# A change to a kernel

A Trainium2 kernel in raw Bass. Each change is traced through the code before it is run; then its result is given, and at the end why.

## The inputs

The reference program's inputs, by name, type and shape:

~~~text
x: float32 [8, 512, 256]
ctx_1024: float32 [8, 512, 256]
L0_attn_Wk: float32 [128, 256]
L0_attn_bk: float32 [128]
L0_attn_Wv: float32 [128, 256]
L0_attn_bv: float32 [128]
L0_attn_Wq: float32 [128, 256]
L0_attn_bq: float32 [128]
L0_attn_Wo: float32 [256, 128]
L0_attn_bo: float32 [256]
L0_xattn_w_q: float32 [256, 256]
L0_xattn_b_q: float32 [256]
L0_xattn_w_k: float32 [256, 256]
L0_xattn_b_k: float32 [256]
L0_xattn_w_v: float32 [256, 256]
L0_xattn_b_v: float32 [256]
L0_xattn_w_o: float32 [256, 256]
L0_xattn_b_o: float32 [256]
L0_ffn_W_qkv: float32 [256, 768]
L0_ffn_b_qkv: float32 [768]
L0_ffn_W_gate: float32 [256, 8]
L0_ffn_b_gate: float32 [8]
L0_ffn_W_experts: float32 [8, 256, 256]
L0_ffn_b_experts: float32 [8, 256]
~~~

## The kernel

This version passes the check below. Parts that the changes do not touch are left out, as marked.

~~~python
from contextlib import ExitStack
import concourse.bass as bass
from concourse import mybir
F32 = mybir.dt.float32
I32 = mybir.dt.int32
F32R = mybir.dt.float32r
ALU = mybir.AluOpType
ACT = mybir.ActivationFunctionType
AX_X = mybir.AxisListType.X
P = 128
B, T, D = 8, 512, 256
DC = D // P
TB = T // P
MEM = 128
H, HD = 16, 16
G, HG = 4, 4
E = 8
TERMS = 3
ROWS = TERMS * HD
VW = HD + 4
SHIFT = 2
SIDES = 2
PAIRS = H // SIDES
HALF = PAIRS // DC
RING = 3
Q_PART = (0, 0, 1)
K_PART = (0, 1, 0)
EPS = 1e-5
DECAY, RATE = 0.99, 0.01
A_AT = [0, 512, 896, 1152]
PHASES = [("C", 0)] + [ph for n in range(B - 1) for ph in (("C", n + 1), ("S", n))] + [("S", B - 1)]
PHASE = {ph: p for p, ph in enumerate(PHASES)}
SLOTS = G * TB
MAX_LEAD = 6
GROUPS = G * len(PHASES)
LIN_FIRST = {"q1": (-23, 0), "k1": (-23, 1), "v1": (-22, 0), "s0": (-22, 1), "s1": (-21, 0), "s23": (-21, 1),
             "o1": (-20, 0), "y01": (-19, 0), "y23": (-19, 1), "kc0": (-18, 0), "cv0": (-18, 0), "x0": (-17, 1),
             "x1": (-16, 0), "cv1": (-16, 1), "qc0": (-15, 0), "kc1": (-15, 1), "qc1": (-14, 0),
             "stats01": (-19, 1), "stats23": (-18, 0), "root": (-18, 0), "apply": (-18, 0),
             "x_bias": (-21, 0), "x1_bias": (-17, 0), "load_xT": (-21, 1), "load_x": (-16, 0), "load_ctx": (-13, 0)}
LIN_SECOND = {"q1": (-6, 1), "k1": (-5, 1), "v1": (-4, 1), "s0": (-3, 0), "s1": (-2, 0), "s23": (-1, 0),
              "o1": (-1, 1), "y01": (1, 0), "y23": (2, 0), "kc0": (2, 1), "x0": (5, 0), "x1": (6, 0), "qc0": (6, 1),
              "cv0": (7, 1), "cv1": (8, 1), "kc1": (10, 1), "qc1": (11, 1),
              "stats01": (2, 0), "stats23": (3, 0), "root": (3, 1), "apply": (4, 0),
              "x_bias": (-4, 0), "x1_bias": (23, 0), "load_xT": (-3, 0), "load_x": (5, 0), "load_ctx": (13, 0)}
LIN = {"q1": (-36, 1), "k1": (-35, 1), "v1": (-34, 1), "s0": (-29, 0), "s1": (-28, 0), "s23": (-25, 0),
       "o1": (-24, 1), "y01": (-21, 0), "y23": (-20, 0), "x0": (-17, 0), "x1": (-16, 0), "kc0": (-14, 1),
       "qc0": (-13, 1), "cv0": (-9, 1), "cv1": (-8, 1), "kc1": (-6, 1), "qc1": (-5, 1),
       "stats01": (-20, 0), "stats23": (-19, 0), "root": (-19, 1), "apply": (-18, 0),
       "x_bias": (-27, 0), "x1_bias": (7, 0), "load_xT": (-33, 0), "load_x": (-17, 0), "load_ctx": (-1, 0)}
MID_LONG = {"hT0": (19, 0), "hT1": (20, 0), "cy0": (20, 1), "cy1": (21, 1), "x2T0": (27, 0), "x2T1": (28, 0),
            "gate": (30, 0), "combT": (32, 0), "be0": (34, 0), "be1": (38, 0), "k3c0": (34, 1), "q3c0": (35, 1),
            "v3a": (38, 1), "v3b": (39, 1), "k3c1": (42, 1), "q3c1": (43, 1),
            "stats01": (21, 1), "stats23": (22, 1), "root": (23, 0), "apply": (23, 1),
            "g_exp": (31, 0), "choose": (31, 1)}
MID_SHORT = {"hT0": (17, 1), "hT1": (18, 0), "cy0": (18, 1), "cy1": (19, 0), "x2T0": (21, 0), "x2T1": (21, 1),
             "k3c0": (22, 0), "q3c0": (22, 1), "gate": (23, 0), "k3c1": (26, 1), "q3c1": (27, 1), "v3a": (28, 1),
             "v3b": (29, 1), "combT": (30, 0), "be0": (31, 0), "be1": (32, 0),
             "stats01": (19, 0), "stats23": (19, 1), "root": (20, 0), "apply": (20, 1),
             "g_exp": (24, 0), "choose": (24, 1)}
MOE_LONG = [(s, 1) for s in (31, 32, 33, 36, 37, 41, 44, 45, 46, 47, 48, 49, 54)] + [(55, 0), (56, 0), (57, 1)]
MOE_FIRST = [(24, 0), (25, 0), (25, 1), (26, 0), (30, 1), (31, 1), (32, 1), (33, 0), (33, 1), (34, 0), (38, 0),
             (38, 1), (39, 0), (40, 0), (41, 1), (42, 0)]
MOE_LAST_BUT_ONE = [(s, 1) for s in (31, 32, 33, 36, 37, 40, 41)] + [(44, 0)] + \
                   [(s, 1) for s in (44, 45, 46, 47, 48, 49, 51, 52)]
MOE_LAST = [(25, 1)] + [(s, 1) for s in range(30, 45)]
MOE_ENTRIES = TB * E // 2 + 2
UNITS_LIN = ("q1", "k1", "v1", "s0", "s1", "s23", "o1", "y01", "y23", "x0", "x1", "kc0", "qc0", "cv0", "cv1", "kc1", "qc1")
UNITS_MID = ("hT0", "hT1", "cy0", "cy1", "x2T0", "x2T1", "k3c0", "q3c0", "gate", "k3c1", "q3c1", "v3a", "v3b",
             "combT", "be0", "be1")
FIRST_HALF, LAST_HALF = 2 * -23, 2 * (SLOTS * len(PHASES) + 8)
def start_of(kind, n):
    return SLOTS * PHASE[kind, n]
def lin_table(n):
    return LIN_FIRST if n == 0 else LIN_SECOND if n == 1 else LIN
def lin_at(task, n):
    slot, half = lin_table(n)[task]
    return 2 * (slot + (start_of("C", n) if n >= 2 else 0)) + half
def mid_at(task, n):
    slot, half = (MID_SHORT if n in (0, B - 1) else MID_LONG)[task]
    return 2 * (slot + start_of("C", n)) + half
def moe_at(n, k):
    table = MOE_FIRST if n == 0 else MOE_LAST if n == B - 1 else MOE_LAST_BUT_ONE if n == B - 2 else MOE_LONG
    slot, half = table[k]
    return 2 * (slot + start_of("C", n)) + half
def plan_units():
    halves = {t: [] for t in range(FIRST_HALF, LAST_HALF + 1)}
    for g in range(GROUPS):
        halves[2 * (4 * g - 2)].append(("shift", g))
    for g in range(GROUPS):
        halves[2 * (4 * g + 5)].append(("heads", g))
    for n in range(B):
        for k in range(TB * E // 2):
            halves[moe_at(n, k)].append((f"moe{k}", n))
    for n in range(B):
        for task in UNITS_MID:
            halves[mid_at(task, n)].append((task, n))
    for n in range(B):
        for task in UNITS_LIN:
# ... lines 100 to 102 left out
UNITS = plan_units()
ORDER = [unit for t in sorted(UNITS) for unit in UNITS[t]]
PLACE = {unit: u for u, unit in enumerate(ORDER)}
SPLITS = ("kc0", "kc1", "qc0", "qc1", "k3c0", "k3c1", "q3c0", "q3c1")
def own_signal(task):
    return task in SPLITS or task in ("be0", "be1", "shift", "heads", "gate") or task.startswith("moe")
TAKEN = {unit: sum(not own_signal(ORDER[v][0]) for v in range(u % 2, u + 1, 2)) for u, unit in enumerate(ORDER)}
ENTRY = {}
for unit in ORDER:
    if unit[0].startswith("moe") or unit[0] in ("be0", "be1"):
        ENTRY[unit] = MOE_ENTRIES * unit[1] + sum(1 for other in ENTRY if other[1] == unit[1])
def plan_others():
    halves = {e: {t: [] for t in range(FIRST_HALF, LAST_HALF + 1)} for e in ("dve", "pool", "act", "sp")}
    for n in range(B):
        for task in ("stats01", "stats23", "root", "apply"):
            halves["dve"][lin_at(task, n)].append((task, 0, n))
            halves["dve"][mid_at(task, n)].append((task, 1, n))
        end = 2 * (start_of("S", n) + SLOTS)
        for task, t in (("sum", 4), ("stats01", 5), ("stats23", 5), ("root", 6), ("apply", 7)):
            halves["dve"][end + t].append((task, 2, n))
        halves["dve"][mid_at("choose", n)].append(("choose", 1, n))
        halves["act"][mid_at("g_exp", n)].append(("g_exp", n))
        halves["pool"][lin_at("x_bias", n)].append(("x_bias", n))
        halves["pool"][lin_at("x1_bias", n)].append(("x1_bias", n))
        for c in range(DC):
            halves["pool"][mid_at(f"x2T{c}", n) + 2].append((f"x2_low{c}", n))
        if n + 1 < B:
            for task in ("load_xT", "load_x", "load_ctx"):
                halves["sp"][lin_at(task, n)].append((task, n + 1))
        halves["sp"][end + 14].append(("out", n))
        for c in range(DC):
            for layer, at, names in (("C", lin_at, ("kc", "qc")), ("S", mid_at, ("k3c", "q3c"))):
                for kind, name in zip("kq", names):
                    halves["sp"][at(f"{name}{c}", n) + 1].append(("stack_" + kind, 2 * PHASE[layer, n] + c))
    for (task, n), k in ENTRY.items():
        t = mid_at(task, n) if task in ("be0", "be1") else moe_at(n, int(task[3:]))
        halves["pool"][t + 1].append((task, n))
    for g in range(GROUPS):
        halves["act"][2 * (4 * g + 4) + 1].append(("oT", g))
        halves["sp"][2 * (4 * g - 2) + 1].insert(0, ("shift", g))
    return halves
OTHERS = plan_others()
EARLY = ("wq1", "wk1", "wv1", "bq1", "bk1", "bv1", "decay", "wo1", "bo1", "ident")
# ... lines 146 to 148 left out
def decoder(nc, x, xT, ctxT, w, out):
    with ExitStack() as ctx:
        def sb(name, shape, dt=F32):
            return ctx.enter_context(nc.sbuf_tensor(name, shape, dt))
        def sem(name):
            return ctx.enter_context(nc.semaphore(name))
        W = {name: sb("w_" + name, list(ap.shape)) for name, ap in w.items() if name != "we"}
# ... lines 156 to 158 left out
        x_s = sb("x_s", [P, TB, D])
# ... lines 160 to 165 left out
        v1 = lin[:, 1280:1280 + TB * MEM].rearrange("p (n m) -> p n m", n=TB)
        headsT = lin[:, 0:DC * T].rearrange("p (c t) -> p c t", c=DC)
        o1T = sb("o1T", [P, T])
        combT = o1T[0:E, :]
        x1 = sb("x1", [P, TB, D])
        x1b = sb("x1b", [P, TB, D])
        x2 = sb("x2", [P, 2, TB, D])
        x2T = sb("x2T", [P, DC, T])
# ... lines 174 to 179 left out
        oT = sb("oT", [P, T])
        heads = sb("heads", [P, TB, D])
# ... lines 182 to 185 left out
        stats = sb("stats", [P, 3, TB, 6])
        mv = sb("mv", [P, 3, TB, 2])
        var = sb("var", [P, 3, TB])
        seed = sb("seed", [P, 3, TB], I32)
        rstd_i = sb("rstd_i", [P, 3, TB], I32)
        rstd = sb("rstd", [P, 3, 3, TB])
        newton = sb("newton", [P, 3, 2, TB])
        g_l = sb("g_l", [P, TB, E])
        g_m = sb("g_m", [P, TB])
        g_e = sb("g_e", [P, TB, E])
# ... lines 196 to 205 left out
        sc = ctx.enter_context(nc.psum_tensor("sc", [P, SIDES, 512], F32))
        mx = ctx.enter_context(nc.psum_tensor("mx", [P, 3, 512], F32))
        ms = ctx.enter_context(nc.psum_tensor("ms", [P, 2, 512], F32))
        op = ctx.enter_context(nc.psum_tensor("op", [P, 512], F32))
        w_in, w_late, we_in = sem("w_in"), sem("w_late"), sem("we_in")
        scaled, we_cut, fills = sem("scaled"), sem("we_cut"), sem("fills")
        x_in, xT_in, ctx_in, y_out = sem("x_in"), sem("xT_in"), sem("ctx_in"), sem("y_out")
# ... lines 213 to 217 left out
        score, exp_out, pv, oT_out = sem("score"), sem("exp_out"), sem("pv"), sem("oT_out")
# ... lines 219 to 221 left out
        rs, heads_out = sem("rs"), sem("heads_out")
        res_out = [sem(f"res_out{k}") for k in range(3)]
        ln_step = [sem(f"ln_step{k}") for k in range(3)]
        ln_out = [sem(f"ln_out{k}") for k in range(3)]
        xb_out, x1b_out, x2_low = sem("xb_out"), sem("x1b_out"), sem("x2_low")
        g_step, g_exp = sem("g_step"), sem("g_exp")
        moe_out, acc = sem("moe_out"), sem("acc")
        LN_STEPS = 4 + 4 + 3 + 9
        G_STEPS = 12
        LATE = tuple(n for n in w if n not in EARLY and n != "we")
        block = ctx.enter_context(nc.Block())
        def unit_bank(unit):
            return ms[:, PLACE[unit] % 2, :]
        def wait_unit(eng, *unit):
            eng.wait_ge(ms_t[PLACE[unit] % 2], PLACE[unit] // 2 + 1)
        def wait_unit_out(eng, task, n):
            if task in SPLITS:
# ... lines 239 to 254 left out
        def _(sp):
            def load(name, n):
                if name == "load_xT":
                    if n >= 1:
                        wait_unit(sp, "v1", n - 1)
                    sp.dma_start(xT_s[:], xT[n:n + 1].rearrange("o (c p) t -> p (o c) t", p=P)).then_inc(xT_in, 16)
                elif name == "load_x":
                    if n >= 1:
                        sp.wait_ge(ln_out[0], TB * n)
                    sp.dma_start(x_s[:], x[n:n + 1].rearrange("o (n p) d -> p (o n) d", p=P)).then_inc(x_in, 16)
                else:
                    if n >= 1:
                        wait_unit(sp, "kc1", n - 1)
                        wait_unit(sp, "cv1", n - 1)
                    sp.dma_start(ctxT_s[:], ctxT[n:n + 1].rearrange("o (c p) t -> p (o c) t", p=P)).then_inc(ctx_in, 16)
            def stack(name, e):
                dst, which = (ks, K_PART) if name == "k" else (qs, Q_PART)
                sp.wait_ge(part_low[name], e + 1)
                if e >= RING:
                    sp.wait_ge(score, 2 * 8 * (e - RING + 1))
                    sp.wait_ge(max_t, 32 * (e - RING + 1))
                for side in range(SIDES):
                    for r in range(TERMS):
                        at = 64 * side + HD * r
                        sp.dma_start(dst[at:at + HD, e % RING, :, :],
                                     part[name][64 * side:64 * side + 64, which[r], :]).then_inc(stack_in[name], 16)
            def shift(g):
                sp.wait_ge(shift_out, g + 1)
                wide = HG // SIDES
                first = wide * (g % 2)
                for side in range(SIDES):
                    at = 64 * side + ROWS
                    rows = SHIFT * wide * TB
                    sp.dma_start(qs[at:at + SHIFT, stack_of(g) % RING, first:first + wide, :]
                                 .rearrange("a h (n t) -> a (h n) t", n=TB),
                                 shift_r[rows * side:rows * side + rows, g % 2, :]).then_inc(shift_in[g % 2], 16)
            def output(n):
                sp.wait_ge(ln_out[2], TB * (n + 1))
                sp.dma_start(out[n:n + 1].rearrange("o (n p) d -> p (o n) d", p=P), x2[:, n % 2, :, :]).then_inc(y_out, 16)
            sp.dma_start(W["wq1"][:], w["wq1"]).then_inc(w_in, 16)
            load("load_xT", 0)
            sp.dma_start(W["wk1"][:], w["wk1"]).then_inc(w_in, 16)
            load("load_x", 0)
            load("load_ctx", 0)
            for name in LATE:
                sp.dma_start(W[name][:], w[name]).then_inc(w_late, 16)
            for c in range(DC):
                sp.dma_start(we_stage[c], w["we"][:, c, :]).then_inc(we_in, 16)
            for t in range(FIRST_HALF, LAST_HALF + 1):
                for task, n in OTHERS["sp"][t]:
                    if task == "shift":
                        shift(n)
                    elif task in ("stack_k", "stack_q"):
                        stack(task[-1], n)
                    elif task == "out":
                        output(n)
                    else:
                        load(task, n)
            sp.wait_ge(y_out, 16 * B)
        @block.tensor
        def _(pe):
# ... lines 316 to 430 left out
            def max_tiles(i):
                g, pair, t, _ = head_tile(i)
                e = stack_of(g)
                if i % 32 == 0:
                    for name in "kq":
                        pe.wait_ge(stack_in[name], 16 * TERMS * SIDES * (e + 1))
                if i >= 2:
                    pe.wait_ge(max_out, i - 1)
                for side in range(SIDES):
                    at = 64 * side
                    mm(mx[:, (i + side) % 3, :], qs[at:at + ROWS, e % RING, 2 * (g % 2) + pair, t * P:t * P + P].bitcast(F32R),
                       ks[at:at + ROWS, e % RING, 2 * (g % 2) + pair, :].bitcast(F32R), True, True).then_inc(max_t, 1)
# ... lines 443 to 455 left out
            def values(s):
                g, kb = s // TB, s % TB
                p = g // G
                pe.wait_ge(exp_out, 2 * s + 2)
                if s % SLOTS == 0:
                    layer, n = PHASES[p]
                    for name in ("cv0", "cv1") if layer == "C" else ("v3a", "v3b"):
                        wait_unit_out(pe, name, n)
                if kb == 0 and g >= 1:
                    pe.wait_ge(oT_out, g)
                for j in range(HG):
                    at = (HG * (g % G) + j) * VW
                    last = mm(op[32 * j:32 * j + 32, :], v2[p % 2][:, kb, at:at + 32],
                              probs[:, (2 * s + j // 2) % 3, j % 2, :], kb == 0, kb == TB - 1)
                last.then_inc(pv, 1)
            pe.wait_ge(w_in, 16 * len(EARLY))
            for t in range(FIRST_HALF, LAST_HALF + 1):
                s, h = t // 2, t % 2
                if ("kc0", 0) in UNITS[t]:
                    pe.wait_ge(w_late, 16 * len(LATE))
                    pe.wait_ge(scaled, 4)
                if 0 <= s < SLOTS * len(PHASES):
                    scores(s, h)
                if 0 <= s + MAX_LEAD < SLOTS * len(PHASES):
                    max_tiles(4 * (s + MAX_LEAD) + 2 * h)
                if h == 0 and 1 <= s <= SLOTS * len(PHASES):
                    if s == 1:
                        pe.wait_ge(fills, 2)
                    values(s - 1)
                for task, n in UNITS[t]:
                    unit(task, n)
        @block.scalar
        def _(act):
            def copy(dst, src, bias=None):
                if bias is None:
                    return nc.scalar.activation(dst, src, ACT.Copy)
                return nc.scalar.activation(dst, src, ACT.Identity, bias=bias, scale=1.0)
            def high(task, n):
                name, c = task[0], int(task[-1])
                e = half_stack(task, n)
                bias = {"kc": W["bk2"], "qc": bq2, "k3": W["bk3"], "q3": bq3}[task[0:2]]
                if e >= 1:
                    act.wait_ge(stack_in[name], 16 * TERMS * SIDES * e)
                wait_unit(act, task, n)
                copy(part[name][:, 0, :].bitcast(F32R), unit_bank((task, n)), bias[:, c:c + 1]).then_inc(part_high[name], 1)
            def take_out(task, n):
# ... lines 502 to 531 left out
                elif task.startswith("moe"):
                    k = ENTRY[task, n]
                    t, pair = int(task[3:]) // (E // 2), int(task[3:]) % (E // 2)
                    wait_unit(act, task, n)
                    act.wait_ge(g_step, G_STEPS * (n + 1))
                    if k >= 2:
                        act.wait_ge(acc, 2 * (k - 1))
                    for j in range(2):
                        e = 2 * pair + j
                        nc.scalar.activation(moe[:, k % 2, j * D:j * D + D], bank[:, j * D:j * D + D], ACT.Copy,
                                             scale=comb[:, t, e:e + 1]).then_inc(moe_out, 1)
            def exps(s, h):
                act.wait_ge(score, 2 * s + h + 1)
                if s - 1 + h >= 1:
                    act.wait_ge(pv, s - 1 + h)
                nc.scalar.activation(probs[:, (2 * s + h) % 3, :, :], sc[:], ACT.Exp).then_inc(exp_out, 1)
            def other(task, n):
                if task == "oT":
                    act.wait_ge(pv, TB * (n + 1))
                    if n >= 1:
                        wait_unit(act, "heads", n - 1)
                    copy(oT[:], op[:]).then_inc(oT_out, 1)
                else:
                    act.wait_ge(g_step, G_STEPS * n + 3)
                    nc.scalar.activation(g_e[:], g_l[:], ACT.Exp).then_inc(g_exp, 1)
            for name in EARLY:
                if name not in ("wq1", "wk1"):
                    act.dma_start(W[name][:], w[name]).then_inc(w_in, 16)
            act.wait_ge(w_in, 16 * len(EARLY))
            for t in range(FIRST_HALF, LAST_HALF + 1):
                s, h = t // 2, t % 2
                if t == lin_at("y01", 0):
                    act.wait_ge(w_late, 16 * len(LATE))
                    nc.scalar.mul(bq2[:], W["bq2"][:], HD ** -0.5).then_inc(scaled, 1)
                    nc.scalar.mul(bq3[:], W["bq3"][:], HD ** -0.5).then_inc(scaled, 1)
# ... lines 567 to 569 left out
                if t == 2 * -12:
                    act.wait_ge(we_in, 16 * DC)
                    for c in range(DC):
                        copy(we_part[0][:, c, :].bitcast(F32R), we_stage[c]).then_inc(we_cut, 1)
                if t == 0:
                    act.wait_ge(we_cut, 2 * DC)
                if 0 <= s < SLOTS * len(PHASES):
                    exps(s, h)
                for task, n in UNITS.get(t - 1, []):
                    if task in SPLITS:
                        high(task, n)
                    else:
                        take_out(task, n)
                for task, n in OTHERS["act"][t]:
                    other(task, n)
        @block.vector
        def _(dve):
            def low(task, n):
                name, c = task[0], int(task[-1])
                e = half_stack(task, n)
                bias = {"kc": W["bk2"], "qc": bq2, "k3": W["bk3"], "q3": bq3}[task[0:2]]
                dve.wait_ge(part_high[name], e + 1)
                nc.vector.scalar_tensor_tensor(out=part[name][:, 1, :].bitcast(F32R), in0=unit_bank((task, n)),
                                               scalar=bias[:, c:c + 1], in1=part[name][:, 0, :], op0=ALU.add,
                                               op1=ALU.subtract).then_inc(part_low[name], 1)
            def values_in(dst, task, n, h, bias):
                return nc.vector.tensor_tensor(
                    dst[:, 2 * h:2 * h + 2, 0:H * VW].rearrange("p n (h d) -> p n h d", h=H)[:, :, :, 0:HD],
# ... lines 598 to 665 left out
            def max_tile(i):
# ... lines 667 to 671 left out
                if i % size == size - 1:
# ... lines 673 to 679 left out
                    nc.vector.scalar_tensor_tensor(out=shift_n[:, g % 2, :, 1, :].bitcast(F32R), in0=m, scalar=-1.0,
                                                   in1=shift_n[:, g % 2, :, 0, :], op0=ALU.mult,
                                                   op1=ALU.subtract).then_inc(shift_cut, 1)
            def norm(task, k, n):
                src = (x_s, x1b, x2[:, n % 2])[k]
                step, base = ln_step[k], LN_STEPS * n
                if task in ("stats01", "stats23"):
                    h = int(task == "stats23")
                    if k == 0:
                        wait_unit_out(dve, ("y01", "y23")[h], n)
                    elif k == 1:
                        wait_unit_out(dve, ("cy0", "cy1")[h], n)
                    else:
                        dve.wait_ge(res_out[2], 2 * n + h + 1)
                    for t in (2 * h, 2 * h + 1):
                        nc.vector.bn_stats(stats[:, k, t, :], src[:, t, :]).then_inc(step, 1)
                elif task == "root":
                    for t in range(TB):
                        dve.wait_ge(step, base + TB)
                        nc.vector.bn_aggr(mv[:, k, t, :], stats[:, k, t, :]).then_inc(step, 1)
                    dve.wait_ge(step, base + 8)
                    nc.vector.tensor_scalar(var[:, k, :], mv[:, k, :, 1], EPS, None, ALU.add).then_inc(step, 1)
                    dve.wait_ge(step, base + 9)
                    nc.vector.tensor_scalar(seed[:, k, :], var[:, k, :].bitcast(I32), 1, None, ALU.logical_shift_right) \
                        .then_inc(step, 1)
                    dve.wait_ge(step, base + 10)
                    nc.vector.tensor_scalar(rstd_i[:, k, :], seed[:, k, :], -1.0, float(0x5F3759DF), ALU.mult, ALU.add) \
                        .then_inc(step, 1)
                    guess = rstd_i[:, k, :].bitcast(F32)
                    for i in range(3):
                        m = base + 11 + 3 * i
                        dve.wait_ge(step, m)
                        nc.vector.scalar_tensor_tensor(out=newton[:, k, 0, :], in0=guess, scalar=-0.5, in1=guess,
                                                       op0=ALU.mult, op1=ALU.mult).then_inc(step, 1)
                        dve.wait_ge(step, m + 1)
                        nc.vector.tensor_tensor(newton[:, k, 1, :], newton[:, k, 0, :], var[:, k, :], ALU.mult) \
                            .then_inc(step, 1)
                        dve.wait_ge(step, m + 2)
                        nc.vector.scalar_tensor_tensor(out=rstd[:, k, i, :], in0=newton[:, k, 1, :], scalar=1.5, in1=guess,
                                                       op0=ALU.add, op1=ALU.mult).then_inc(step, 1)
                        guess = rstd[:, k, i, :]
                else:
                    dst = (x1, x2[:, n % 2], x2[:, n % 2])[k]
                    if k == 0 and n >= 1:
                        dve.wait_ge(x1b_out, n)
                    if k == 1 and n == 0:
                        dve.wait_ge(we_cut, 2 * DC)
                    if k == 1 and n >= 2:
                        dve.wait_ge(y_out, 16 * (n - 1))
                    dve.wait_ge(step, base + LN_STEPS)
                    for t in range(TB):
                        nc.vector.tensor_scalar(dst[:, t, :], src[:, t, :], mv[:, k, t, 0:1], rstd[:, k, 2, t:t + 1],
                                                ALU.subtract, ALU.mult).then_inc(ln_out[k], 1)
            def last_sum(n):
                dve.wait_ge(acc, 2 * MOE_ENTRIES * (n + 1))
                dve.wait_ge(heads_out, G * (PHASE["S", n] + 1))
                for h in range(2):
                    nc.vector.tensor_tensor(x2[:, n % 2, 2 * h:2 * h + 2, :], heads[:, 2 * h:2 * h + 2, :],
                                            x2[:, n % 2, 2 * h:2 * h + 2, :], ALU.add).then_inc(res_out[2], 1)
            def choose(n):
                def g_wait(k):
                    dve.wait_ge(g_step, G_STEPS * n + k)
                wide = [P, TB, E]
                dve.wait_ge(g_exp, n + 1)
                nc.vector.tensor_reduce(g_s[:, 0, :], g_e[:], AX_X, ALU.add).then_inc(g_step, 1)
                g_wait(4)
                nc.vector.reciprocal(g_s[:, 1, :], g_s[:, 0, :]).then_inc(g_step, 1)
                g_wait(5)
                nc.vector.tensor_tensor(g_p[:], g_e[:],
                                        g_s[:, 1, :].rearrange("p (n o) -> p n o", o=1).broadcast_to(wide),
                                        ALU.mult).then_inc(g_step, 1)
                g_wait(6)
                mine = g_p[:].rearrange("p n (e o) -> p n e o", o=1).broadcast_to([P, TB, E, E])
                theirs = g_p[:].rearrange("p n (o e) -> p n o e", o=1).broadcast_to([P, TB, E, E])
                nc.vector.tensor_tensor(above[:], theirs, mine, ALU.is_gt).then_inc(g_step, 1)
                nc.vector.tensor_tensor(tied[:], theirs, mine, ALU.is_equal).then_inc(g_step, 1)
                g_wait(8)
                earlier = W["earlier"][:].rearrange("p (o m) -> p o m", o=1).broadcast_to([P, TB, E * E])
                nc.vector.tensor_tensor(tied[:].rearrange("p n e m -> p n (e m)"),
                                        tied[:].rearrange("p n e m -> p n (e m)"), earlier, ALU.mult) \
                    .then_inc(g_step, 1)
                g_wait(9)
                nc.vector.tensor_tensor(above[:], above[:], tied[:], ALU.add).then_inc(g_step, 1)
                g_wait(10)
                nc.vector.tensor_reduce(rank[:], above[:], AX_X, ALU.add).then_inc(g_step, 1)
                g_wait(11)
                if n >= 1:
                    dve.wait_ge(moe_out, 2 * MOE_ENTRIES * n)
                nc.vector.scalar_tensor_tensor(out=comb[:], in0=rank[:], scalar=2.0, in1=g_p[:],
                                               op0=ALU.is_lt, op1=ALU.mult).then_inc(g_step, 1)
            for n in range(2):
                nc.vector.memset(v2[n][:], 1.0).then_inc(fills, 1)
            for side in range(SIDES):
                nc.vector.memset(ks[64 * side + 32:64 * side + 64, :, :, :], 1.0).then_inc(fills, 1)
            dve.wait_ge(w_in, 16 * len(EARLY))
            dve.wait_ge(fills, 4)
            for t in range(FIRST_HALF, LAST_HALF + 1):
                s, h = t // 2, t % 2
                if t == lin_at("kc0", 0) + 1:
                    dve.wait_ge(w_late, 16 * len(LATE))
                if 0 <= s + MAX_LEAD < SLOTS * len(PHASES):
                    for side in range(SIDES):
# ... lines 782 to 784 left out
                for task, k, n in OTHERS["dve"][t]:
                    if task == "choose":
                        choose(n)
                    elif task == "sum":
                        last_sum(n)
                    else:
                        norm(task, k, n)
        @block.gpsimd
        def _(pool):
            def other(task, n):
                if task == "x_bias":
                    pool.wait_ge(x_in, 16 * (n + 1))
                    nc.gpsimd.tensor_tensor(x_s[:], x_s[:],
                                            W["bo1"][:].rearrange("p (o d) -> p o d", o=1).broadcast_to([P, TB, D]),
                                            ALU.add).then_inc(xb_out, 1)
                elif task == "x1_bias":
                    pool.wait_ge(ln_out[0], TB * (n + 1))
                    if n >= 1:
                        pool.wait_ge(ln_out[1], TB * n)
                    nc.gpsimd.tensor_tensor(x1b[:], x1[:],
                                            W["bo2"][:].rearrange("p (o d) -> p o d", o=1).broadcast_to([P, TB, D]),
                                            ALU.add).then_inc(x1b_out, 1)
                elif task in ("x2_low0", "x2_low1"):
                    c = int(task[-1])
                    wait_unit_out(pool, f"x2T{c}", n)
                    nc.gpsimd.tensor_tensor(x2T_part[1][:, c, :].bitcast(F32R), x2T[:, c, :], x2T_part[0][:, c, :],
                                            ALU.subtract).then_inc(x2_low, 1)
                elif task in ("be0", "be1"):
                    k, h = ENTRY[task, n], int(task[2])
                    pool.wait_ge(moe_out, 2 * k + 2)
                    if k >= 1:
                        pool.wait_ge(acc, 2 * k)
                    nc.gpsimd.tensor_tensor(x2[:, n % 2, 2 * h:2 * h + 2, :], x2[:, n % 2, 2 * h:2 * h + 2, :],
                                            moe[:, k % 2, :].rearrange("p (n d) -> p n d", n=2), ALU.add).then_inc(acc, 2)
                else:
                    k, t = ENTRY[task, n], int(task[3:]) // (E // 2)
                    for j in range(2):
                        pool.wait_ge(moe_out, 2 * k + j + 1)
                        if k + j >= 1:
                            pool.wait_ge(acc, 2 * k + j)
                        nc.gpsimd.tensor_tensor(x2[:, n % 2, t, :], x2[:, n % 2, t, :], moe[:, k % 2, j * D:j * D + D],
                                                ALU.add).then_inc(acc, 1)
            pool.wait_ge(w_in, 16 * len(EARLY))
            for t in range(FIRST_HALF, LAST_HALF + 1):
                if t == lin_at("x1_bias", 0):
                    pool.wait_ge(w_late, 16 * len(LATE))
                if t == 2 * -12:
                    for c in range(DC):
                        pool.wait_ge(we_cut, DC + c)
                        nc.gpsimd.tensor_tensor(we_part[1][:, c, :].bitcast(F32R), we_stage[c], we_part[0][:, c, :],
                                                ALU.subtract).then_inc(we_cut, 1)
                for task, n in OTHERS["pool"][t]:
                    other(task, n)
def by_chunk(a):
    return a.reshape(DC, P, -1).transpose(1, 0, 2)
def head_rows(a):
    return a.reshape(DC, H // DC // SIDES, SIDES, HD, -1).transpose(0, 2, 3, 1, 4).reshape(D, -1)
def kernel(**inputs):
# ... lines 843 to 875 left out
    ap = {n: nc.dram_tensor(n, a.shape, F32, kind="ExternalInput").ap() for n, a in arrays.items()}
    out = nc.dram_tensor("out_0", x.shape, F32, kind="ExternalOutput").ap()
# ... lines 878 to 881 left out
~~~

## The check

Each version is built for the chip and then run in the instruction-level simulator with its race detector on. The run must end, and the outputs must be finite and agree with the reference within bounds. A version can fail by a data race, a semaphore race, a deadlock, NaN or inf, wrong values, a read of memory that it has not written, or a refusal by the build. The simulator fills memory that was never written with NaN and refuses most reads of bytes that still belong to an earlier tile.

## Change 1, to the kernel above

~~~diff
--- before.py
+++ after.py
@@ -36,39 +36,43 @@
 LIN_FIRST = {"q1": (-23, 0), "k1": (-23, 1), "v1": (-22, 0), "s0": (-22, 1), "s1": (-21, 0), "s23": (-21, 1),
              "o1": (-20, 0), "y01": (-19, 0), "y23": (-19, 1), "kc0": (-18, 0), "cv0": (-18, 0), "x0": (-17, 1),
              "x1": (-16, 0), "cv1": (-16, 1), "qc0": (-15, 0), "kc1": (-15, 1), "qc1": (-14, 0),
-             "stats01": (-19, 1), "stats23": (-18, 0), "root": (-18, 0), "apply": (-18, 0),
+             "stats01": (-19, 1), "stats23": (-18, 0), "aggr": (-18, 0), "root": (-18, 0), "apply01": (-18, 0),
+             "apply23": (-18, 0),
              "x_bias": (-21, 0), "x1_bias": (-17, 0), "load_xT": (-21, 1), "load_x": (-16, 0), "load_ctx": (-13, 0)}
 LIN_SECOND = {"q1": (-6, 1), "k1": (-5, 1), "v1": (-4, 1), "s0": (-3, 0), "s1": (-2, 0), "s23": (-1, 0),
-              "o1": (-1, 1), "y01": (1, 0), "y23": (2, 0), "kc0": (2, 1), "x0": (5, 0), "x1": (6, 0), "qc0": (6, 1),
+              "o1": (0, 1), "y01": (1, 0), "y23": (2, 0), "kc0": (2, 1), "x0": (5, 0), "x1": (5, 0), "qc0": (6, 1),
               "cv0": (7, 1), "cv1": (8, 1), "kc1": (10, 1), "qc1": (11, 1),
-              "stats01": (2, 0), "stats23": (3, 0), "root": (3, 1), "apply": (4, 0),
-              "x_bias": (-4, 0), "x1_bias": (23, 0), "load_xT": (-3, 0), "load_x": (5, 0), "load_ctx": (13, 0)}
+              "stats01": (2, 0), "stats23": (3, 0), "aggr": (3, 0), "root": (3, 1), "apply01": (4, 0), "apply23": (4, 1),
+              "x_bias": (-4, 0), "x1_bias": (24, 0), "load_xT": (-3, 0), "load_x": (5, 0), "load_ctx": (13, 0)}
 LIN = {"q1": (-36, 1), "k1": (-35, 1), "v1": (-34, 1), "s0": (-29, 0), "s1": (-28, 0), "s23": (-25, 0),
        "o1": (-24, 1), "y01": (-21, 0), "y23": (-20, 0), "x0": (-17, 0), "x1": (-16, 0), "kc0": (-14, 1),
        "qc0": (-13, 1), "cv0": (-9, 1), "cv1": (-8, 1), "kc1": (-6, 1), "qc1": (-5, 1),
-       "stats01": (-20, 0), "stats23": (-19, 0), "root": (-19, 1), "apply": (-18, 0),
-       "x_bias": (-27, 0), "x1_bias": (7, 0), "load_xT": (-33, 0), "load_x": (-17, 0), "load_ctx": (-1, 0)}
-MID_LONG = {"hT0": (19, 0), "hT1": (20, 0), "cy0": (20, 1), "cy1": (21, 1), "x2T0": (27, 0), "x2T1": (28, 0),
-            "gate": (30, 0), "combT": (32, 0), "be0": (34, 0), "be1": (38, 0), "k3c0": (34, 1), "q3c0": (35, 1),
+       "stats01": (-20, 0), "stats23": (-19, 0), "aggr": (-19, 1), "root": (-18, 0), "apply01": (-18, 1),
+       "apply23": (-17, 0),
+       "x_bias": (-27, 0), "x1_bias": (7, 0), "load_xT": (-33, 0), "load_x": (-17, 1), "load_ctx": (-1, 0)}
+MID_LONG = {"hT0": (19, 0), "hT1": (20, 0), "cy0": (21, 1), "cy1": (22, 1), "x2T0": (27, 0), "x2T1": (28, 0),
+            "gate": (29, 0), "combT": (32, 0), "be0": (33, 0), "be1": (36, 0), "k3c0": (34, 1), "q3c0": (35, 1),
             "v3a": (38, 1), "v3b": (39, 1), "k3c1": (42, 1), "q3c1": (43, 1),
-            "stats01": (21, 1), "stats23": (22, 1), "root": (23, 0), "apply": (23, 1),
-            "g_exp": (31, 0), "choose": (31, 1)}
-MID_SHORT = {"hT0": (17, 1), "hT1": (18, 0), "cy0": (18, 1), "cy1": (19, 0), "x2T0": (21, 0), "x2T1": (21, 1),
-             "k3c0": (22, 0), "q3c0": (22, 1), "gate": (23, 0), "k3c1": (26, 1), "q3c1": (27, 1), "v3a": (28, 1),
-             "v3b": (29, 1), "combT": (30, 0), "be0": (31, 0), "be1": (32, 0),
-             "stats01": (19, 0), "stats23": (19, 1), "root": (20, 0), "apply": (20, 1),
-             "g_exp": (24, 0), "choose": (24, 1)}
-MOE_LONG = [(s, 1) for s in (31, 32, 33, 36, 37, 41, 44, 45, 46, 47, 48, 49, 54)] + [(55, 0), (56, 0), (57, 1)]
-MOE_FIRST = [(24, 0), (25, 0), (25, 1), (26, 0), (30, 1), (31, 1), (32, 1), (33, 0), (33, 1), (34, 0), (38, 0),
-             (38, 1), (39, 0), (40, 0), (41, 1), (42, 0)]
+            "stats01": (22, 1), "stats23": (23, 1), "aggr": (24, 0), "root": (24, 1), "apply01": (25, 1),
+            "apply23": (26, 0), "g_exp": (30, 0), "choose": (30, 1)}
+MID_SHORT = {"hT0": (19, 0), "hT1": (19, 1), "cy0": (20, 1), "cy1": (20, 1), "x2T0": (22, 1), "x2T1": (22, 1),
+             "k3c0": (23, 0), "q3c0": (23, 1), "gate": (24, 0), "k3c1": (27, 1), "q3c1": (28, 1), "v3a": (29, 1),
+             "v3b": (31, 1), "combT": (32, 0), "be0": (33, 0), "be1": (36, 0),
+             "stats01": (21, 0), "stats23": (21, 0), "aggr": (21, 0), "root": (21, 1), "apply01": (22, 0),
+             "apply23": (22, 0), "g_exp": (25, 0), "choose": (25, 0)}
+LAST = {"sum": (3, 0), "stats01": (4, 0), "stats23": (4, 1), "aggr": (5, 0), "root": (5, 1), "apply01": (7, 0),
+        "apply23": (8, 0), "out": (9, 0)}
+MOE_LONG = [(s, 1) for s in (31, 32, 33, 36, 37, 41, 44, 45, 46, 47, 48, 49, 52)] + [(55, 0), (56, 0), (57, 1)]
+MOE_FIRST = [(25, 1), (26, 1), (27, 0), (28, 0), (29, 0), (30, 1), (31, 0), (32, 1), (33, 0), (33, 1), (36, 1), (37, 0),
+             (39, 0), (40, 0), (41, 0), (41, 1)]
 MOE_LAST_BUT_ONE = [(s, 1) for s in (31, 32, 33, 36, 37, 40, 41)] + [(44, 0)] + \
-                   [(s, 1) for s in (44, 45, 46, 47, 48, 49, 51, 52)]
-MOE_LAST = [(25, 1)] + [(s, 1) for s in range(30, 45)]
+                   [(s, 1) for s in (44, 45, 46, 47, 48, 49, 50, 51)]
+MOE_LAST = [(s, 1) for s in (25, 26, 30)] + [(s, 1) for s in range(32, 45)]
 MOE_ENTRIES = TB * E // 2 + 2
 UNITS_LIN = ("q1", "k1", "v1", "s0", "s1", "s23", "o1", "y01", "y23", "x0", "x1", "kc0", "qc0", "cv0", "cv1", "kc1", "qc1")
 UNITS_MID = ("hT0", "hT1", "cy0", "cy1", "x2T0", "x2T1", "k3c0", "q3c0", "gate", "k3c1", "q3c1", "v3a", "v3b",
              "combT", "be0", "be1")
-FIRST_HALF, LAST_HALF = 2 * -23, 2 * (SLOTS * len(PHASES) + 8)
+FIRST_HALF, LAST_HALF = 2 * -23, 2 * (SLOTS * len(PHASES) + 10)
 def start_of(kind, n):
     return SLOTS * PHASE[kind, n]
 def lin_table(n):
@@ -79,6 +83,9 @@
 def mid_at(task, n):
     slot, half = (MID_SHORT if n in (0, B - 1) else MID_LONG)[task]
     return 2 * (slot + start_of("C", n)) + half
+def last_at(task, n):
+    slot, half = LAST[task]
+    return 2 * (slot + start_of("S", n) + SLOTS) + half
 def moe_at(n, k):
     table = MOE_FIRST if n == 0 else MOE_LAST if n == B - 1 else MOE_LAST_BUT_ONE if n == B - 2 else MOE_LONG
     slot, half = table[k]
@@ -88,7 +95,7 @@
     for g in range(GROUPS):
         halves[2 * (4 * g - 2)].append(("shift", g))
     for g in range(GROUPS):
-        halves[2 * (4 * g + 5)].append(("heads", g))
+        halves[2 * (4 * g + 6)].append(("heads", g))
     for n in range(B):
         for k in range(TB * E // 2):
             halves[moe_at(n, k)].append((f"moe{k}", n))
@@ -114,31 +121,36 @@
 def plan_others():
     halves = {e: {t: [] for t in range(FIRST_HALF, LAST_HALF + 1)} for e in ("dve", "pool", "act", "sp")}
     for n in range(B):
-        for task in ("stats01", "stats23", "root", "apply"):
+        for task in ("stats01", "stats23", "aggr"):
             halves["dve"][lin_at(task, n)].append((task, 0, n))
             halves["dve"][mid_at(task, n)].append((task, 1, n))
-        end = 2 * (start_of("S", n) + SLOTS)
-        for task, t in (("sum", 4), ("stats01", 5), ("stats23", 5), ("root", 6), ("apply", 7)):
-            halves["dve"][end + t].append((task, 2, n))
+            halves["dve"][last_at(task, n)].append((task, 2, n))
+        halves["pool"][lin_at("root", n)].append(("root", 0, n))
+        halves["pool"][mid_at("root", n)].append(("root", 1, n))
+        for task in ("sum", "root", "apply01", "apply23"):
+            halves["pool"][last_at(task, n)].append((task, 2, n))
+        for task in ("apply01", "apply23"):
+            halves["act"][lin_at(task, n)].append((task, 0, n))
+            halves["act"][mid_at(task, n)].append((task, 1, n))
         halves["dve"][mid_at("choose", n)].append(("choose", 1, n))
-        halves["act"][mid_at("g_exp", n)].append(("g_exp", n))
-        halves["pool"][lin_at("x_bias", n)].append(("x_bias", n))
-        halves["pool"][lin_at("x1_bias", n)].append(("x1_bias", n))
+        halves["act"][mid_at("g_exp", n)].append(("g_exp", 1, n))
+        halves["pool"][lin_at("x_bias", n)].append(("x_bias", 0, n))
+        halves["pool"][lin_at("x1_bias", n)].append(("x1_bias", 1, n))
         for c in range(DC):
-            halves["pool"][mid_at(f"x2T{c}", n) + 2].append((f"x2_low{c}", n))
+            halves["pool"][mid_at(f"x2T{c}", n) + 2].append((f"x2_low{c}", 1, n))
         if n + 1 < B:
             for task in ("load_xT", "load_x", "load_ctx"):
                 halves["sp"][lin_at(task, n)].append((task, n + 1))
-        halves["sp"][end + 14].append(("out", n))
+        halves["sp"][last_at("out", n)].append(("out", n))
         for c in range(DC):
             for layer, at, names in (("C", lin_at, ("kc", "qc")), ("S", mid_at, ("k3c", "q3c"))):
                 for kind, name in zip("kq", names):
                     halves["sp"][at(f"{name}{c}", n) + 1].append(("stack_" + kind, 2 * PHASE[layer, n] + c))
     for (task, n), k in ENTRY.items():
         t = mid_at(task, n) if task in ("be0", "be1") else moe_at(n, int(task[3:]))
-        halves["pool"][t + 1].append((task, n))
+        halves["pool"][t + 1].append((task, 1, n))
     for g in range(GROUPS):
-        halves["act"][2 * (4 * g + 4) + 1].append(("oT", g))
+        halves["act"][2 * (4 * g + 4) + 1].append(("oT", g, None))
         halves["sp"][2 * (4 * g - 2) + 1].insert(0, ("shift", g))
     return halves
 OTHERS = plan_others()
@@ -186,10 +198,9 @@
         stats = sb("stats", [P, 3, TB, 6])
         mv = sb("mv", [P, 3, TB, 2])
         var = sb("var", [P, 3, TB])
-        seed = sb("seed", [P, 3, TB], I32)
-        rstd_i = sb("rstd_i", [P, 3, TB], I32)
-        rstd = sb("rstd", [P, 3, 3, TB])
-        newton = sb("newton", [P, 3, 2, TB])
+        rstd = sb("rstd", [P, 3, TB])
+        drop = sb("drop", [P, 2, TB])
+        power = sb("power", [P, TB])
         g_l = sb("g_l", [P, TB, E])
         g_m = sb("g_m", [P, TB])
         g_e = sb("g_e", [P, TB, E])
@@ -226,7 +237,7 @@
         xb_out, x1b_out, x2_low = sem("xb_out"), sem("x1b_out"), sem("x2_low")
         g_step, g_exp = sem("g_step"), sem("g_exp")
         moe_out, acc = sem("moe_out"), sem("acc")
-        LN_STEPS = 4 + 4 + 3 + 9
+        LN_STEPS = 4 + 4 + 3
         G_STEPS = 12
         LATE = tuple(n for n in w if n not in EARLY and n != "we")
         block = ctx.enter_context(nc.Block())
@@ -471,7 +482,7 @@
             pe.wait_ge(w_in, 16 * len(EARLY))
             for t in range(FIRST_HALF, LAST_HALF + 1):
                 s, h = t // 2, t % 2
-                if ("kc0", 0) in UNITS[t]:
+                if t == lin_at("kc0", 0):
                     pe.wait_ge(w_late, 16 * len(LATE))
                     pe.wait_ge(scaled, 4)
                 if 0 <= s < SLOTS * len(PHASES):
@@ -480,10 +491,11 @@
                     max_tiles(4 * (s + MAX_LEAD) + 2 * h)
                 if h == 0 and 1 <= s <= SLOTS * len(PHASES):
                     if s == 1:
-                        pe.wait_ge(fills, 2)
+                        pe.wait_ge(fills, 3)
                     values(s - 1)
-                for task, n in UNITS[t]:
-                    unit(task, n)
+                if h == 1:
+                    for task, n in UNITS[t - 1] + UNITS[t]:
+                        unit(task, n)
         @block.scalar
         def _(act):
             def copy(dst, src, bias=None):
@@ -545,12 +557,24 @@
                 if s - 1 + h >= 1:
                     act.wait_ge(pv, s - 1 + h)
                 nc.scalar.activation(probs[:, (2 * s + h) % 3, :, :], sc[:], ACT.Exp).then_inc(exp_out, 1)
-            def other(task, n):
+            def other(task, k, n):
                 if task == "oT":
-                    act.wait_ge(pv, TB * (n + 1))
-                    if n >= 1:
-                        wait_unit(act, "heads", n - 1)
+                    act.wait_ge(pv, TB * (k + 1))
+                    if k >= 1:
+                        wait_unit(act, "heads", k - 1)
                     copy(oT[:], op[:]).then_inc(oT_out, 1)
+                elif task in ("apply01", "apply23"):
+                    src, dst = ((x_s, x1), (x1b, x2[:, n % 2]))[k]
+                    if k == 0 and n >= 1:
+                        act.wait_ge(x1b_out, n)
+                    if k == 1 and n == 0:
+                        act.wait_ge(we_cut, 2 * DC)
+                    if k == 1 and n >= 2:
+                        act.wait_ge(y_out, 16 * (n - 1))
+                    act.wait_ge(ln_step[k], LN_STEPS * (n + 1))
+                    for t in (0, 1) if task == "apply01" else (2, 3):
+                        nc.scalar.activation(dst[:, t, :], src[:, t, :], ACT.Identity, bias=drop[:, k, t:t + 1],
+                                             scale=rstd[:, k, t:t + 1]).then_inc(ln_out[k], 1)
                 else:
                     act.wait_ge(g_step, G_STEPS * n + 3)
                     nc.scalar.activation(g_e[:], g_l[:], ACT.Exp).then_inc(g_exp, 1)
@@ -580,8 +604,8 @@
                         high(task, n)
                     else:
                         take_out(task, n)
-                for task, n in OTHERS["act"][t]:
-                    other(task, n)
+                for task, k, n in OTHERS["act"][t]:
+                    other(task, k, n)
         @block.vector
         def _(dve):
             def low(task, n):
@@ -693,49 +717,10 @@
                         dve.wait_ge(res_out[2], 2 * n + h + 1)
                     for t in (2 * h, 2 * h + 1):
                         nc.vector.bn_stats(stats[:, k, t, :], src[:, t, :]).then_inc(step, 1)
-                elif task == "root":
+                else:
+                    dve.wait_ge(step, base + TB)
                     for t in range(TB):
-                        dve.wait_ge(step, base + TB)
                         nc.vector.bn_aggr(mv[:, k, t, :], stats[:, k, t, :]).then_inc(step, 1)
-                    dve.wait_ge(step, base + 8)
-                    nc.vector.tensor_scalar(var[:, k, :], mv[:, k, :, 1], EPS, None, ALU.add).then_inc(step, 1)
-                    dve.wait_ge(step, base + 9)
-                    nc.vector.tensor_scalar(seed[:, k, :], var[:, k, :].bitcast(I32), 1, None, ALU.logical_shift_right) \
-                        .then_inc(step, 1)
-                    dve.wait_ge(step, base + 10)
-                    nc.vector.tensor_scalar(rstd_i[:, k, :], seed[:, k, :], -1.0, float(0x5F3759DF), ALU.mult, ALU.add) \
-                        .then_inc(step, 1)
-                    guess = rstd_i[:, k, :].bitcast(F32)
-                    for i in range(3):
-                        m = base + 11 + 3 * i
-                        dve.wait_ge(step, m)
-                        nc.vector.scalar_tensor_tensor(out=newton[:, k, 0, :], in0=guess, scalar=-0.5, in1=guess,
-                                                       op0=ALU.mult, op1=ALU.mult).then_inc(step, 1)
-                        dve.wait_ge(step, m + 1)
-                        nc.vector.tensor_tensor(newton[:, k, 1, :], newton[:, k, 0, :], var[:, k, :], ALU.mult) \
-                            .then_inc(step, 1)
-                        dve.wait_ge(step, m + 2)
-                        nc.vector.scalar_tensor_tensor(out=rstd[:, k, i, :], in0=newton[:, k, 1, :], scalar=1.5, in1=guess,
-                                                       op0=ALU.add, op1=ALU.mult).then_inc(step, 1)
-                        guess = rstd[:, k, i, :]
-                else:
-                    dst = (x1, x2[:, n % 2], x2[:, n % 2])[k]
-                    if k == 0 and n >= 1:
-                        dve.wait_ge(x1b_out, n)
-                    if k == 1 and n == 0:
-                        dve.wait_ge(we_cut, 2 * DC)
-                    if k == 1 and n >= 2:
-                        dve.wait_ge(y_out, 16 * (n - 1))
-                    dve.wait_ge(step, base + LN_STEPS)
-                    for t in range(TB):
-                        nc.vector.tensor_scalar(dst[:, t, :], src[:, t, :], mv[:, k, t, 0:1], rstd[:, k, 2, t:t + 1],
-                                                ALU.subtract, ALU.mult).then_inc(ln_out[k], 1)
-            def last_sum(n):
-                dve.wait_ge(acc, 2 * MOE_ENTRIES * (n + 1))
-                dve.wait_ge(heads_out, G * (PHASE["S", n] + 1))
-                for h in range(2):
-                    nc.vector.tensor_tensor(x2[:, n % 2, 2 * h:2 * h + 2, :], heads[:, 2 * h:2 * h + 2, :],
-                                            x2[:, n % 2, 2 * h:2 * h + 2, :], ALU.add).then_inc(res_out[2], 1)
             def choose(n):
                 def g_wait(k):
                     dve.wait_ge(g_step, G_STEPS * n + k)
@@ -769,10 +754,11 @@
                                                op0=ALU.is_lt, op1=ALU.mult).then_inc(g_step, 1)
             for n in range(2):
                 nc.vector.memset(v2[n][:], 1.0).then_inc(fills, 1)
+            nc.vector.memset(power[:], -0.5).then_inc(fills, 1)
             for side in range(SIDES):
                 nc.vector.memset(ks[64 * side + 32:64 * side + 64, :, :, :], 1.0).then_inc(fills, 1)
             dve.wait_ge(w_in, 16 * len(EARLY))
-            dve.wait_ge(fills, 4)
+            dve.wait_ge(fills, 5)
             for t in range(FIRST_HALF, LAST_HALF + 1):
                 s, h = t // 2, t % 2
                 if t == lin_at("kc0", 0) + 1:
@@ -785,12 +771,34 @@
                 for task, k, n in OTHERS["dve"][t]:
                     if task == "choose":
                         choose(n)
-                    elif task == "sum":
-                        last_sum(n)
                     else:
                         norm(task, k, n)
         @block.gpsimd
         def _(pool):
+            def norm(task, k, n):
+                step, base = ln_step[k], LN_STEPS * n
+                if task == "sum":
+                    pool.wait_ge(acc, 2 * MOE_ENTRIES * (n + 1))
+                    pool.wait_ge(heads_out, G * (PHASE["S", n] + 1))
+                    for h in range(2):
+                        nc.gpsimd.tensor_tensor(x2[:, n % 2, 2 * h:2 * h + 2, :], heads[:, 2 * h:2 * h + 2, :],
+                                                x2[:, n % 2, 2 * h:2 * h + 2, :], ALU.add).then_inc(res_out[2], 1)
+                elif task == "root":
+                    pool.wait_ge(step, base + 8)
+                    nc.gpsimd.tensor_scalar(var[:, k, :], mv[:, k, :, 1], EPS, None, ALU.add).then_inc(step, 1)
+                    pool.wait_ge(step, base + 9)
+                    nc.gpsimd.tensor_tensor(rstd[:, k, :], var[:, k, :], power[:], ALU.pow).then_inc(step, 1)
+                    pool.wait_ge(step, base + 10)
+                    if k < 2:
+                        nc.gpsimd.scalar_tensor_tensor(out=drop[:, k, :], in0=mv[:, k, :, 0], scalar=-1.0, in1=rstd[:, k, :],
+                                                       op0=ALU.mult, op1=ALU.mult).then_inc(step, 1)
+                    else:
+                        pool.sem_inc(step, 1)
+                else:
+                    pool.wait_ge(step, base + LN_STEPS)
+                    for t in (0, 1) if task == "apply01" else (2, 3):
+                        nc.gpsimd.tensor_scalar(x2[:, n % 2, t, :], x2[:, n % 2, t, :], mv[:, 2, t, 0:1], rstd[:, 2, t:t + 1],
+                                                ALU.subtract, ALU.mult).then_inc(ln_out[2], 1)
             def other(task, n):
                 if task == "x_bias":
                     pool.wait_ge(x_in, 16 * (n + 1))
@@ -825,6 +833,7 @@
                         nc.gpsimd.tensor_tensor(x2[:, n % 2, t, :], x2[:, n % 2, t, :], moe[:, k % 2, j * D:j * D + D],
                                                 ALU.add).then_inc(acc, 1)
             pool.wait_ge(w_in, 16 * len(EARLY))
+            pool.wait_ge(fills, 5)
             for t in range(FIRST_HALF, LAST_HALF + 1):
                 if t == lin_at("x1_bias", 0):
                     pool.wait_ge(w_late, 16 * len(LATE))
@@ -833,8 +842,11 @@
                         pool.wait_ge(we_cut, DC + c)
                         nc.gpsimd.tensor_tensor(we_part[1][:, c, :].bitcast(F32R), we_stage[c], we_part[0][:, c, :],
                                                 ALU.subtract).then_inc(we_cut, 1)
-                for task, n in OTHERS["pool"][t]:
-                    other(task, n)
+                for task, k, n in OTHERS["pool"][t]:
+                    if task in ("sum", "root", "apply01", "apply23"):
+                        norm(task, k, n)
+                    else:
+                        other(task, n)
 def by_chunk(a):
     return a.reshape(DC, P, -1).transpose(1, 0, 2)
 def head_rows(a):
~~~

### Trace

1. Hunks in order.
- Schedule tables: "root" and "apply" split into "aggr", "root", "apply01", "apply23". The rows for `hT`, `cy`, `x2T`, `gate`, `be` and moe move, and a `LAST` table is new. `LAST_HALF` grows by 4.
- `plan_units`: `heads` moves from slot 4g+5 to 4g+6.
- `plan_others`: root goes to Pool. Apply goes to ACT for k=0,1 and to Pool for k=2. `sum` goes to Pool.
- Buffers: `seed`, `rstd_i` and `newton` go; `drop` and `power` arrive; `rstd` becomes [P,3,TB].
- `LN_STEPS` 20 -> 11. `fills` now ends at 5, and PE waits for 3.
- PE issues the units of both halves at h==1.
- ACT gets applies. DVE loses root, apply and sum. Pool gets `norm`.

2. Does the `ln_step` count still close? There are 4 `bn_stats` and 4 `bn_aggr`, making 8. Then `var` gives 9, `rstd` 10, and `drop` or `pool.sem_inc` 11, which is `LN_STEPS`. For n=0 the waits are 4, 8, 9, 10, 11; for n=7 base is 77 and the last wait is 88. The bare `sem_inc` follows `pool.wait_ge(step, base + 10)`, so `pow` has completed first. The count closes.

3. Can DVE's stats for n+1 meet Pool's waits for n?
- k=0: `load_x` waits `ln_out[0]` for `TB * n`, so the reload of `x_s` follows all four applies of the previous n.
- k=1: `x1_bias` waits `ln_out[1] >= TB * n`.
- k=2: stats wait `res_out[2]`, raised by Pool's sum, which Pool issues after finishing the root waits for n.

The k=0 and k=1 take-outs that consume these buffers are in unseen lines, but their data flow runs through `load_x` and `x1_bias`. Nothing printed lets an early increment in. The same chains protect `drop`, `rstd` and `mv`.

4. Did moving apply drop waits? The DVE branch had `x1b_out` for n, `we_cut` for `2 * DC`, `y_out` for `16 * (n - 1)`, and the step wait. All four reappear on ACT. The sum's `acc` and `heads_out` waits reappear on Pool. `power` is written by a DVE memset and Pool waits `fills` for 5, so that is covered. PE's wait for 3 covers both `v2` memsets, which are first. ACT's `bias` and `scale` are [P,1] fp32 SBUF operands, a form ScalarE takes.

5. Are the new Pool instructions legal? All operands are in SBUF. The Trainium skill does not say whether GpSimd takes `ALU.pow` in `tensor_tensor`, or a `scalar_tensor_tensor`. This remains a risk of refusal, not a finding.

6. Does issuing even-half units at h==1 block? PE at t odd issues `scores(s, 1)` before the units, and ACT at that t runs `exps(s, 1)` and then takes out `UNITS[t-1]`. So units of the even half drain while PE sits in the list. At t=45 the list contains the shift and heads of slot 22, then `x2T0` and `x2T1` of n=0. The two-bank rotation needs the shift and heads take-outs, which belong to t=45. No cycle appears there.

7. Do the oT and heads moves agree? oT(g) is on ACT at (4g+4, 1) and waits heads(g-1), placed at slot 4g+2. heads(g) sits at 4g+6. The final heads of a phase is at end+2, before `sum` at end+3. That agrees.

8. Does the later `hT` collide with something sharing its bytes? `headsT = lin[:, 0:DC * T]` is `lin` columns 0 to 1023, and `v1` is columns 1280 to 1791. `A_AT = [0, 512, 896, 1152]` describes widths 512, 384, 256 and 128, ending at 1280, exactly where `v1` starts. The allocation lines are left out, but this fit says the s0, s1 and s23 results occupy `lin[:, 0:1280]`. The projections q1 and k1 cannot be there: before the change q1(2) came at slot 12 and hT0(0) at 17, before s0(2) could use q1 at 19.

9. The slots by hand. `PHASE["C", 2]` is 3, so C2 starts at 48. s0(2) is at 48-29 = (19,0), s1(2) at (20,0), s23(2) at (23,0), and o1(2), their reader, at (24,1). These LIN entries are unchanged. For n=0, `MID_SHORT` formerly had hT0 (17,1), hT1 (18,0), cy0 (18,1), cy1 (19,0). In half 38, the mid units are appended before the lin units, so cy1(0) preceded s0(2) on PE. MATMULs start and complete in program order, so the s0 take-out followed the last `headsT` read without an explicit wait.

10. After the change: hT0 (19,0), hT1 (19,1), cy0 and cy1 (20,1). The PE order is hT0(0), s0(2), hT1(0), s1(2), cy0(0), cy1(0). There is no shift or heads in slots 19 or 20, and no `MOE_FIRST` entry. So hT0 puts `headsT` chunk 0 into columns 0:512, and s0 puts its scores into 0:512 right after, before cy0 and cy1 read the chunk.

11. Does the bank rotation order it? The six units alternate banks a,b,a,b,a,b. By the `TAKEN` parity, s1 follows s0's take-out, cy0 follows hT1's, and cy1 follows s1's. cy0 does not need s1's take-out, so the write of `lin[:, 512:896]` by s1 and cy0's read of chunk 1 are unordered if cy0 reads both chunks. hT0 and s0 use different banks, so bank waits order neither of their two writes.

12. Could an unseen wait close it? `take_out` and `unit` are partly left out. A wait of s0's take-out for cy1(0) would instead stall the taking engine before slot 20's work, which PE needs to reach cy1, giving a hang; it would not give a correct run. An ordering of the writes alone would leave overwritten values.

13. Are other n affected? For n=1, C1 starts at 16, so hT0 is at 35 and cy1 at 38; s0(3) is at 80-29=51, and o1(2) is over at 24. For n=7 no later lin units exist. Only n=0 collides.

14. Weighing: counts, moved waits and `heads` close; Pool legality is open. The n=0 `headsT` reads now lie after the n=2 score writes into columns they share, with no printed line ordering them. The forecast is a data race on `lin`, with a hang or wrong values as alternatives if hidden waits exist. The left-out allocation of the scores is the main doubt.

Verdict before the run: it fails with a data race (chance of passing: 24 in 100).

### Result

The version was refused by the build.

~~~text
ValueError: I-15221: Engine Pool is invalid for TensorScalarPtr instruction. Must be DVE. A scalar_tensor_tensor runs only on the Vector engine (DVE), and the compiler refuses the program. Use nc.vector.scalar_tensor_tensor
  line 890, in kernel: decoder(nc, ap["in_x"], ap["in_xT"], ap["in_ctxT"], {n: ap["in_" + n] for n in weights}, out)
  line 776, in decoder: @block.gpsimd
  line 847, in _: norm(task, k, n)
  line 793, in norm: nc.gpsimd.scalar_tensor_tensor(out=drop[:, k, :], in0=mv[:, k, :, 0], scalar=-1.0, in1=rstd[:, k, :],
~~~

## Trying a fix

The message names Engine Pool and a TensorScalarPtr instruction. Its frames end at line 793, `nc.gpsimd.scalar_tensor_tensor(out=drop[:, k, :], ...)`, reached through `norm(task, k, n)` at line 847. Trace step 5 left this form open as a risk. The change set it off by moving root to Pool and adding `drop`, which ACT takes as a bias and which must hold minus mean times `rstd`. A repair must form the same product from instructions of other kinds. Here `tensor_scalar` negates the mean, which `tensor_tensor` then multiplies by `rstd`. The second reads what the first wrote, so it needs a counted wait: var 9, `pow` 10, negation 11, product 12. `LN_STEPS` must be 12, and the k == 2 branch, which has no `drop`, must add 2. Keeping this on Pool preserves the split of work. The other printed `scalar_tensor_tensor` calls are all on `nc.vector`.

~~~diff
--- before.py
+++ after.py
@@ -238,5 +238,5 @@
         g_step, g_exp = sem("g_step"), sem("g_exp")
         moe_out, acc = sem("moe_out"), sem("acc")
-        LN_STEPS = 4 + 4 + 3
+        LN_STEPS = 4 + 4 + 4
         G_STEPS = 12
         LATE = tuple(n for n in w if n not in EARLY and n != "we")
@@ -791,8 +791,9 @@
                     pool.wait_ge(step, base + 10)
                     if k < 2:
-                        nc.gpsimd.scalar_tensor_tensor(out=drop[:, k, :], in0=mv[:, k, :, 0], scalar=-1.0, in1=rstd[:, k, :],
-                                                       op0=ALU.mult, op1=ALU.mult).then_inc(step, 1)
+                        nc.gpsimd.tensor_scalar(drop[:, k, :], mv[:, k, :, 0], -1.0, None, ALU.mult).then_inc(step, 1)
+                        pool.wait_ge(step, base + 11)
+                        nc.gpsimd.tensor_tensor(drop[:, k, :], drop[:, k, :], rstd[:, k, :], ALU.mult).then_inc(step, 1)
                     else:
-                        pool.sem_inc(step, 1)
+                        pool.sem_inc(step, 2)
                 else:
                     pool.wait_ge(step, base + LN_STEPS)
~~~

The refused instruction is gone, and every norm now closes at 12, which both apply paths await through `LN_STEPS`. The negation sits behind the same waits as the old write of `drop`, so no new overlap with ACT's reads arises. Left open are `ALU.pow` and the pointer scalars of `tensor_scalar` on Pool, and `pool.sem_inc`. The larger risk is the n=0 overlap of `headsT` with the likely scores of n=2 in `lin`, which the refusal may have hidden. Chance of passing: 37 in 100.

The patched version failed with a data race.

~~~text
RaceCondition: Single-core race (core 0)
WRITE(lin) without proper synchronization with prior op WRITE(lin) which is Activation instruction #87, but this WRITE is only synchronized with Activation instructions through #85.
Prior Instruction I-8800 : ACT Activation wait:S[ms_t1]>=24 out=[dt.float32@lin_set:[[1792, 128], [1, 512]]] in=[dt.float32@ms_set+512:[[1024, 128], [1, 512]], 0, 1, 0] func=ActivationFunctionType.Copy  update:S[ms_out1]++1
Current Instruction I-11894 : DVE TensorTensor wait:S[ms_t0]>=25 out=[dt.float32@lin_set:[[1792, 128], [1, 512]]] in=[dt.float32@ms_set:[[1024, 128], [1, 512]], dt.float32@w_decay_set:[[512, 128], [1, 512]]] op=AluOpType.mult  update:S[ms_out0]++1
~~~

### A second try, on top of the first

The first try's cause was right and the refusal is gone; the overlap it hid, found in trace steps 10 and 11, now shows. Both writes name `lin` with row 1792 and columns 0 to 511. The prior one is a Copy on bank 1 waiting for 24, which is unit place 47, `hT0` of n=0. The current one is the decay multiply on bank 0 waiting for 25, place 48, `s0` of n=2. The change put `hT0` at (19, 0), the half of `s0` at 48 - 29, and `cy0`, `cy1` at (20, 1), after `s1` at (20, 0). A wait between the writes would only overwrite `headsT` before `cy0` and `cy1` read it. The repair must place both score units after `cy1`. Editing `LIN` leaves the changed mid schedule intact: (-27, 0) and (-27, 1) are (21, 0) and (21, 1) at n=2.

~~~diff
--- before.py
+++ after.py
@@ -45,5 +45,5 @@
               "stats01": (2, 0), "stats23": (3, 0), "aggr": (3, 0), "root": (3, 1), "apply01": (4, 0), "apply23": (4, 1),
               "x_bias": (-4, 0), "x1_bias": (24, 0), "load_xT": (-3, 0), "load_x": (5, 0), "load_ctx": (13, 0)}
-LIN = {"q1": (-36, 1), "k1": (-35, 1), "v1": (-34, 1), "s0": (-29, 0), "s1": (-28, 0), "s23": (-25, 0),
+LIN = {"q1": (-36, 1), "k1": (-35, 1), "v1": (-34, 1), "s0": (-27, 0), "s1": (-27, 1), "s23": (-25, 0),
        "o1": (-24, 1), "y01": (-21, 0), "y23": (-20, 0), "x0": (-17, 0), "x1": (-16, 0), "kc0": (-14, 1),
        "qc0": (-13, 1), "cv0": (-9, 1), "cv1": (-8, 1), "kc1": (-6, 1), "qc1": (-5, 1),
~~~

PE now issues `cy1` of n=0 before `s0` of n=2, so a score take-out that waits for its matmul also follows the `headsT` reads. `s23` and `o1` still come later. Slot 21 has no shift or heads; for later n the slot holds `s0`, one moe unit and `s1`, whose bank wait is on `s0`, taken in that same odd half. The shifted bank parity and further tight places of the new tables remain the risk. Chance of passing: 62 in 100.

The patched version passed the check.

The run confirms the pair: without the refused call and with the later score units, the check passes, though the patched version was not run on a chip. It cures both faults and gives up earlier starts for `s0` and `s1` from n=2 on; the `s1` move was not tested alone. Three sentences of the tries are too strong. "A repair must form" leaves out what the message itself offers, the same instruction on `nc.vector` with the waits between the engines. For "must add 2", a count kept per `k` would serve. For "must place", the `hT` and `cy` units could instead all come before `s0`. That `cy0` and `cy1` read `headsT` rests on left-out lines.

## Why change 1 failed

Two rules decide the case. The first is the build's own: a `scalar_tensor_tensor` runs only on the Vector engine. Before the change the root arithmetic stood on `nc.vector`, which protected it.

The second is that bytes may be rewritten only after their last reader. `headsT` shares columns of `lin` with the scores, and neither a bank wait nor any other wait ordered the two writes. Before the change the order of units on PE protected them: in half 38 the mid units are appended before the lin units, so `cy1` of n=0 came before `s0` of n=2. A take-out that waits for `s0` then also followed the last `headsT` read, since MATMULs start and complete in program order. The new `MID_SHORT` slots took that order away, and the check saw it only once the program could be built.

On a chip. The build refuses this version, so no program exists and nothing reaches a chip.

The trace in hindsight. Two faults stood in the change, and the trace met both. Step 5 met the refused form and left it as "a risk of refusal, not a finding". A refusal is met before any race, so the forecast named the fault that showed second. The printed code gave a hint, though no proof: every printed `scalar_tensor_tensor` of the passing kernel stands on `nc.vector`. The rest of step 5's doubt was empty, for the patched version keeps `ALU.pow` on Pool.

Steps 9 and 10 hold. The race they lead to was reported once the build went through, on the two writes to columns 0 to 511 that step 10 names. Step 11's remark that bank waits order neither write agrees with that report. The `lin` layout that step 8 inferred is borne out for those columns; the columns of `s1` were not reported.

To carry over. When a change moves an instruction to another engine, settle first whether that engine accepts the form: `scalar_tensor_tensor` is refused on Pool, and the build is met before any race. Then recount the slots of units that share a buffer, because order that came only from their places in a schedule is lost when the table moves, and a refusal can hide that.
